# A change to a kernel

A Trainium2 kernel in raw Bass for eight cores. Each change is traced through the code before it is run; then its result is given, and at the end why.

## The inputs

The reference program's inputs, by name, type and shape, before any split over the cores:

~~~text
L0_attn_x: float32 [4, 2048, 256]
L0_attn_mask: bool [512, 512]
L0_attn_Wq: float32 [256, 256]
L0_attn_bq: float32 [256]
L0_attn_Wk: float32 [256, 256]
L0_attn_bk: float32 [256]
L0_attn_Wv: float32 [256, 256]
L0_attn_bv: float32 [256]
L0_attn_Wo: float32 [256, 256]
L0_attn_bo: float32 [256]
L0_ffn_w_gate: float32 [704, 256]
L0_ffn_w_up: float32 [704, 256]
L0_ffn_w_down: float32 [256, 704]
L0_c: float32 [4, 256]
L0_wmod: float32 [256, 1536]
~~~

## The kernel

This version passes the check below. Parts that the changes do not touch are left out, as marked.

~~~python
from contextlib import ExitStack
import concourse.bass as bass
from concourse import mybir
ALU = mybir.AluOpType
ACT = mybir.ActivationFunctionType
F32 = mybir.dt.float32
F32R = mybir.dt.float32r
AX_X = mybir.AxisListType.X
CORES = 8
P = 128
D = 256
COLUMNS = 17
DC = D // P
HEADS, DH = 16, 16
HPC = HEADS // DC
RG = 4
RW = P // RG
SETS = HEADS // RG
VE = DH + 1
FF = 704
FC = (FF + P - 1) // P
FL = FF - (FC - 1) * P
BLK = 16
SEQ = 2048
PAST = SEQ // 2 // P
OWN = SEQ // 2 // P
TILES = PAST + OWN
GT = 4
GW = GT * P
GROUPS = TILES // GT
LN_EPS = 1e-5
ATT_EPS = 1e-6
SIX = 1.0 / 6.0
TINY = 1e-12
ROUND_K = float(2 ** 22 - 4)
ROUND_C = float(2 ** 22 + 4)
TIE = 1.0 + 2.0 ** -22
HALF = FF // 2
UNITS = FC + 2 * DC
FFN_SLOT = TILES
FFN_LEAD = 4
GAIN_SLOT = 5
LAST_SLOT = FFN_SLOT + OWN + 3
SCALE_IN, DIVIDE_IN, ROUND_IN, FINISH_IN = ({k + lag: [k] for k in range(FC)} for lag in range(-1, 3))
for table, slots in ((SCALE_IN, (5, 6, 8, 9)), (DIVIDE_IN, (6, 7, 9, 10)), (ROUND_IN, (8, 9, 10, 11)), (FINISH_IN, (9, 10, 11, 12))):
    for k, slot in zip(range(FC, UNITS), slots):
        table[slot] = table.get(slot, []) + [k]
ABS_IN = dict(ROUND_IN)
WEIGHT_JOBS_IN = {4: [("gu", 0, 0, 0)], 5: [("gu", 0, 1, 0), ("gu", 0, 0, 1)], 6: [("gu", 0, 1, 1)], 7: [("gu", 1, 0, 0)],
                  8: [("gu", 1, 1, 0)], 9: [("gu", 1, 0, 1), ("gu", 1, 1, 1)], 11: [("wd", 0)], 13: [("wd", 1)], 14: [("wd", 2)]}
STATS_IN, NORM_IN = {0: 2, 1: 3}, {3: 2, 6: 3}
WARM_UP = 18
WEIGHT_JOBS = [job for s in sorted(WEIGHT_JOBS_IN) for job in WEIGHT_JOBS_IN[s]]
GU_JOBS = sum(job[0] == "gu" for job in WEIGHT_JOBS)
WD_JOBS = len(WEIGHT_JOBS) - GU_JOBS
def blocks(ap):
    return ap.rearrange("p (n b) -> p n b", b=BLK)
def per_block(ap, n):
    return ap.unsqueeze(2).broadcast_to([ap.shape[0], n, BLK])
def is_own(t):
    return PAST <= t < TILES
NO_JOBS = [[], [], [], []]
def front_jobs(s):
    g = s // GT + 1
    if g >= GROUPS:
        return None, NO_JOBS
    jobs = [[], [], ["xT0", "xT1"], []], [["q0"], [], ["q1", "k0"], ["k1"]], [["v0"], [], ["v1", "kt0"], ["kt1"]]
    return g, {1: jobs[0], 2: jobs[1] if g * GT >= PAST else NO_JOBS, 3: jobs[2] if g * GT >= PAST else NO_JOBS}.get(s % GT, NO_JOBS)
def work_banks():
    bank, turn = {}, 0
    start = [("mod",), ("front", 0, "xT0"), ("front", 0, "xT1")]
    late = {1: [("gain",)], 2: [("rows", 0)], 3: [("rows", 1)]}
    order = {-1: start}
    for s in range(TILES + 2):
        jobs = [("kv", s)] if s < PAST else []
        g, front = front_jobs(s)
        front = [[("front", g, j) for j in place] for place in front]
        jobs += front[0] + ([("mT", s - 2)] if is_own(s - 2) else []) + front[1] + front[2]
        jobs += ([("y", s - 2)] if is_own(s - 2) else []) + front[3]
        jobs += late.get(s, []) + [("weights",) + j for j in WEIGHT_JOBS_IN.get(s, [])]
        order[s] = jobs
    for s in sorted(order):
        common = (0, 1, 2, 3, 6, 7) if s < PAST - 1 else (6, 7)
        if s == PAST - 1:
            common, turn = (1, 2, 3, 0, 6, 7), 0
        for job in order[s]:
            bank[job] = common[turn % len(common)]
            turn += 1
    return order, bank
def adaln_block(nc, x_first, x_own, columns, kv_bias, rows_in, wqkvT, woT_in, w_gate, w_up, w_down, wmod, out):
    x_tiles = (x_first.rearrange("(s p) d -> p s d", p=P), x_own.rearrange("(s p) d -> p s d", p=P))
    out_tiles = out.rearrange("(s p) d -> p s d", p=P)
    JOBS, BANK = work_banks()
    with ExitStack() as ctx:
        prep = ExitStack()
        def sb(name, shape, dtype=F32, stack=ctx):
            return stack.enter_context(nc.sbuf_tensor(name, shape, dtype))
        def sem(name):
            return ctx.enter_context(nc.semaphore(name))
        X = sb("X", [P, OWN, D])
        guH, guL = (sb(n, [P, DC, 2 * FF], F32R) for n in ("guH", "guL"))
        wdH, wdL = (sb(n, [P, FC, D], F32R) for n in ("wdH", "wdL"))
        sb_row, cb_row = sb("sb_row", [P, D]), sb("cb_row", [P, D])
        rstd1, nmr1 = sb("rstd1", [P, OWN]), sb("nmr1", [P, OWN])
        ident = sb("ident", [P, P])
        mhalf = sb("mhalf", [P, GT])
        wqkv = sb("wqkv", [P, DC, 3 * D])
        woT = sb("woT", [P, DC, D])
        gabo = sb("gabo", [P, D])
        rows_sb = sb("rows_sb", [P, 2, D])
        bv_row, bo_row = rows_sb[:, 0, :], rows_sb[:, 1, :]
        small = sb("small", [P, COLUMNS])
        flag, parity, headmask, bqk, cT = (small[:, lo:hi] for lo, hi in ((0, 1), (1, 3), (3, 11), (11, 15), (15, 17)))
        bqk1, bqkn = sb("bqk1", [P, 4]), sb("bqkn", [P, 4])
        mod_f = sb("mod_f", [P, 4])
        causal = sb("causal", [P, P])
        minus_one = sb("minus_one", [P, 1])
        bnst, mv = sb("bnst", [P, GT, 6]), sb("mv", [P, GROUPS, GT, 2])
        var_eps, rstd, nmr = (sb(n, [P, GROUPS, GT]) for n in ("var_eps", "rstd", "nmr"))
        xn = sb("xn", [P, GT, D])
        hT = sb("hT", [P, 2, DC, GW])
        hqTH, hqTL = (sb(n, [P, 2, FC, P], F32R) for n in ("hqTH", "hqTL"))
        ex = sb("ex", [P, 2, GW])
        ek = sb("ek", [P, 2, D])
        phiT = sb("phiT", [P, 2, 4, GW])
        q_one = sb("q_one", [P, 2, DC, 2, P])
        ktok = sb("ktok", [P, 2, GT, D])
        vext = sb("vext", [P, 2, GT, HEADS, VE])
        sT = sb("sT", [P, 2, HEADS, P])
        state = sb("state", [P, 2, SETS, RG, RW])
        numT_sb = sb("numT_sb", [P, SETS, P])
        den, rden = sb("den", [P, HEADS]), sb("rden", [P, HEADS])
        merged = sb("merged", [P, 2, D])
        mergedT = sb("mergedT", [P, 2, DC, P])
        bnst1, mv1 = sb("bnst1", [P, 2, 6]), sb("mv1", [P, 2, 2])
        var_eps1 = sb("var_eps1", [P, 2])
        x_past = phiT[:].rearrange("p a c n -> p (a c n)")[:, 0:PAST * D].rearrange("p (t d) -> p t d", d=D)
        raw_gu = sb("raw_gu", [P, 2 * FC, D], stack=prep)
        raw_d = sb("raw_d", [P, DC, FF], stack=prep)
        wmod_sb = sb("wmod_sb", [P, DC, 6 * D], stack=prep)
        wo_raw = sb("wo_raw", [P, DC, D], stack=prep)
        siluT = sb("siluT", [P, DC], stack=prep)
        silu_rep = sb("silu_rep", [P, DC, P], stack=prep)
        brow = sb("brow", [2, 2 * D], stack=prep)
        ones, onesR = sb("ones", [2, P], stack=prep), sb("onesR", [2, P], F32R, prep)
        kvbH, kvb_rest = sb("kvbH", [2, 2 * D], F32R, prep), sb("kvb_rest", [2, 2 * D], stack=prep)
        kvb_parts = sb("kvb_parts", [2, 2 * D], F32R, prep)
        ga_row = sb("ga_row", [P, D], stack=prep)
        gains = sb("gains", [P, DC], stack=prep)
        qv, qa = (sb(n, [P, 2, 2 * D], stack=prep) for n in ("qv", "qa"))
        qs = sb("qs", [P, 2 * D], stack=prep)
        gu_whole = sb("gu_whole", [P, FF], stack=prep)
        gsign, gabs = sb("gsign", [P, D], stack=prep), sb("gabs", [P, D], stack=prep)
        amax, sclr, rcp, nsc = (sb(n, [P, UNITS, 2 * D // BLK], stack=prep) for n in ("amax", "sclr", "rcp", "nsc"))
        prep.close()
        NX, NH = D // BLK, FF // BLK
        FA = FC // 2
# ... lines 158 to 165 left out
        banks = ctx.enter_context(nc.psum_tensor("banks", [P, 8, 512], F32))
# ... lines 167 to 178 left out
        in_mod = [sem(f"in_mod{j}") for j in range(2)]
        names = """consts zeroed silu_ready bqk_ready onecol_ready mod_full mod_ready kvb_ready
            kvbH_ready kvb_step kvb_parts_ready gain_full gain_step gain_ready rows_full rows_ready gabo_step gabo_ready
            wo_ready absmax_ready scale_ready nsc_ready rcp_ready v_ready a_ready s_ready q_ready wq_ready
            weights_full weightsH_ready guL_ready wdL_ready""".split()
        W = {n: sem("w_" + n) for n in names}
# ... lines 185 to 189 left out
        S = {n: sem("att_" + n) for n in names}
        names = """xn xc h2 xmax xsc xnsc xr xv xa xs xqn xq xT xTH xTL gu sg h hmax hsc hnsc hr hv ha hs hqn hq hTa hTb
            hqTHa hqTHb hqTLa hqTLb y ysb out last_out pad""".split()
        F = {n: sem("f_" + n + "_ready") for n in names}
        stored = sem("stored")
        def after(engine, semaphore, count):
            if count > 0:
                engine.wait_ge(semaphore, count)
# ... lines 198 to 200 left out
        def weight_parts(job):
            if job[0] == "wd":
                k = 2 * job[1]
                if k + 2 < FC:
                    return "wd", [(P, 0, k), (P, D, k + 1)]
                return "wd", [(P, 0, k), (FL, D, k + 1)]
            _, m, kc, part = job
            w = 512 if part == 0 else FF - 512
            return "gu", (kc, m * FF + 512 * part, w)
        def last_of_part(n):
            return max([m + 1 for m in range(n) if WEIGHT_JOBS[m][3] == WEIGHT_JOBS[n][3]], default=0)
        def phi_of(t):
            return phiT[:, (t // GT) % 2, :, (t % GT) * P:(t % GT + 1) * P]
        def work(*job):
            return banks[:, BANK[job], :]
        def x_of(t):
            return X[:, t - PAST, :] if t >= PAST else x_past[:, t, :]
        QK = ("q0", "q1", "k0", "k1")
        def pieces(T):
            return ((0, FA * P), (FA * P, FF)) if T in (0, OWN - 1) else ((0, FF),)
        def made(T, piece=None):
            if T < 0:
                return 0
            return sum(len(pieces(t)) for t in range(T)) + (len(pieces(T)) if piece is None else piece + 1)
        block = ctx.enter_context(nc.Block())
        @block.sync
        def _(sp):
            def load_x(g):
                half, at = divmod(GT * g, PAST)
                target = (x_past, X)[half]
                sp.dma_start(target[:, at:at + GT, :], x_tiles[half][:, at:at + GT, :]).then_inc(in_x[g], 16)
            def load_gu(m, w):
                sp.dma_start(raw_gu[:, FC * m:FC * m + FC - 1, :],
                             w[0:(FC - 1) * P, :].rearrange("(j p) d -> p j d", p=P)).then_inc(in_gu[m], 16)
                sp.dma_start(raw_gu[0:FL, FC * m + FC - 1, :], w[(FC - 1) * P:FF, :]).then_inc(in_gu[m], 16)
# ... lines 236 to 248 left out
            for T in range(OWN):
                if T < OWN - 1:
                    sp.wait_ge(F["out"], T + 1)
                else:
                    sp.wait_ge(F["last_out"], 1)
                sp.dma_start(out_tiles[:, T, :], X[:, T, :]).then_inc(stored, 16)
            sp.wait_ge(stored, 16 * OWN)
        @block.gpsimd
        def _(pool):
            def constants():
                for m in range(2):
                    nc.gpsimd.memset(raw_gu[FL:P, FC * m + FC - 1, :], 0.0).then_inc(W["zeroed"], 1)
                pool.wait_ge(W["zeroed"], 2)
                nc.gpsimd.memset(ident[:], 0.0).then_inc(W["consts"], 1)
                nc.gpsimd.memset(causal[:], 1.0).then_inc(W["consts"], 1)
                nc.gpsimd.memset(mhalf[:], -0.5).then_inc(W["consts"], 1)
                nc.gpsimd.memset(ones[:], 1.0).then_inc(W["consts"], 1)
                nc.gpsimd.memset(minus_one[:], -1.0).then_inc(W["consts"], 1)
                nc.gpsimd.memset(state[:].rearrange("p a j r e -> p (a j r e)"), 0.0).then_inc(S["padded"], 1)
                pool.wait_ge(W["consts"], 5)
                nc.gpsimd.affine_select(out=ident[:], in_=ident[:], compare_op=ALU.not_equal, fill=1.0,
                                        base=0, pattern=[[-1, P]], channel_multiplier=1).then_inc(W["consts"], 1)
                nc.gpsimd.affine_select(out=causal[:], in_=causal[:], compare_op=ALU.is_ge, fill=0.0,
                                        base=0, pattern=[[1, P]], channel_multiplier=-1).then_inc(W["consts"], 1)
            def front_rstd(g):
                pool.wait_ge(S["ve_ready"], g + 1)
                nc.gpsimd.tensor_tensor(rstd[:, g], var_eps[:, g], mhalf[:], ALU.pow).then_inc(S["rstd_ready"], 1)
            def fp4_divide(k):
                n = width[k] // BLK
                pool.wait_ge(W["rcp_ready"], k + 1)
                after(pool, W["q_ready"], k - 1)
                nc.gpsimd.tensor_tensor(blocks(qv[:, k % 2, 0:width[k]]), blocks(units[k]),
                                        per_block(rcp[:, k, 0:n], n), ALU.mult).then_inc(W["v_ready"], 1)
# ... lines 282 to 295 left out
            def weights_low(job):
                n = WEIGHT_JOBS.index(job)
                kc, lo, w = weight_parts(job)[1]
                pool.wait_ge(W["weightsH_ready"], n + 1)
                nc.gpsimd.tensor_tensor(guL[:, kc, lo:lo + w], gu_whole[:, lo % FF:lo % FF + w], guH[:, kc, lo:lo + w],
                                        ALU.subtract).then_inc(W["guL_ready"], 1)
            def output_weights():
                pool.wait_ge(in_wo, 16)
                pool.wait_ge(in_rows, 16)
                pool.wait_ge(W["gabo_step"], 3)
                nc.gpsimd.tensor_tensor(woT[:], wo_raw[:], ga_row[:].unsqueeze(1).broadcast_to([P, DC, D]),
                                        ALU.mult).then_inc(W["wo_ready"], 1)
                nc.gpsimd.tensor_tensor(gabo[:], bo_row, ga_row[:], ALU.mult).then_inc(W["gabo_ready"], 1)
            def attention(s):
                if is_own(s):
                    u = s - PAST
                    b = sT[:, u % 2, HPC:HEADS]
                    pool.wait_ge(S["copyB_ready"], u + 1)
                    nc.gpsimd.affine_select(out=b, in_=b, compare_op=ALU.is_ge, fill=0.0, base=0,
                                            pattern=[[0, HPC], [1, P]], channel_multiplier=-1).then_inc(S["maskB_ready"], 1)
                if is_own(s - 3) and (s - 3) % 2:
                    n, two = (s - 3 - PAST) // 2 + 1, slice(s - 4 - PAST, s - 2 - PAST)
                    pool.wait_ge(S["var1_ready"], n)
                    nc.gpsimd.tensor_tensor(rstd1[:, two], var_eps1[:], mhalf[:, 0:2], ALU.pow).then_inc(S["rstd1_ready"], 1)
            def feed_forward(T):
                def there(ahead):
                    return 0 <= T + ahead < OWN
                if there(-3) and T - 3 < OWN - 1:
                    pool.wait_ge(F["ysb"], T - 2)
# ... lines 325 to 366 left out
            for s in range(-1, LAST_SLOT):
                for job in WEIGHT_JOBS_IN.get(s - 1, []):
                    if job[0] == "gu":
                        weights_low(job)
                if s >= 0:
                    attention(s)
                for k in FINISH_IN.get(s, []):
                    fp4_scale(k)
                for k in DIVIDE_IN.get(s, []):
                    fp4_divide(k)
                if s in STATS_IN:
                    front_rstd(STATS_IN[s])
                if s == GAIN_SLOT + 1:
                    output_weights()
                if is_own(s - 1):
                    pool.wait_ge(S["xn_ready"], (s - 1) // GT * GT + GT)
                    pool.wait_ge(W["gabo_ready"], 1)
                    nc.gpsimd.tensor_tensor(x_of(s - 1), x_of(s - 1), gabo[:], ALU.add).then_inc(S["xg_ready"], 1)
                if s >= FFN_SLOT - FFN_LEAD:
                    if s == FFN_SLOT - FFN_LEAD:
                        pool.wait_ge(S["kvproj_ready"], PAST)
                        pool.wait_ge(W["rows_ready"], 2)
                    if s == FFN_SLOT:
                        pool.wait_ge(W["guL_ready"], GU_JOBS)
                        pool.wait_ge(W["wdL_ready"], WD_JOBS)
                    feed_forward(s - FFN_SLOT)
        @block.scalar
        def _(act):
            def loads():
                act.dma_start(small[:], columns).then_inc(in_small, 16)
                act.dma_start(brow[:], kv_bias).then_inc(in_bias, 16)
            def condition():
                act.wait_ge(in_small, 16)
                nc.scalar.activation(siluT[:], cT, ACT.Silu).then_inc(W["silu_ready"], 1)
                nc.scalar.activation(silu_rep[:], cT.unsqueeze(2).broadcast_to([P, DC, P]), ACT.Silu).then_inc(W["silu_ready"], 1)
            def biases_high():
                act.wait_ge(W["kvb_ready"], 1)
                act.wait_ge(W["consts"], 5)
                nc.scalar.activation(kvbH[:], brow[:], ACT.Copy)
                nc.scalar.activation(onesR[:], ones[:], ACT.Copy).then_inc(W["kvbH_ready"], 1)
            def rows(n):
                act.wait_ge(W["rows_full"], n + 1)
                b = work("rows", n)
                if n == 0:
                    nc.scalar.activation(ga_row[:], b[:, 0:D], ACT.Copy)
                    nc.scalar.activation(sb_row[:], b[:, D:2 * D], ACT.Copy).then_inc(W["rows_ready"], 1)
                else:
                    nc.scalar.activation(cb_row[:], b[:, 0:D], ACT.Copy, bias=1.0).then_inc(W["rows_ready"], 1)
            def fp4_abs(k):
                act.wait_ge(W["v_ready"], k + 1)
                after(act, W["wq_ready"], k - 1)
                nc.scalar.activation(qa[:, k % 2, 0:width[k]], qv[:, k % 2, 0:width[k]], ACT.Abs,
                                     scale=ROUND_K).then_inc(W["a_ready"], 1)
            def weights_high(job):
                n = WEIGHT_JOBS.index(job)
                b = work("weights", *job)
                act.wait_ge(W["weights_full"], n + 1)
                kind, parts = weight_parts(job)
                if kind == "gu":
                    kc, lo, w = parts
                    after(act, W["guL_ready"], last_of_part(n))
                    nc.scalar.activation(guH[:, kc, lo:lo + w], b[:, 0:w], ACT.Copy)
                    last = nc.scalar.activation(gu_whole[:, lo % FF:lo % FF + w], b[:, 0:w], ACT.Copy)
                else:
                    for rows_, col, k in parts:
                        last = nc.scalar.activation(wdH[0:rows_, k, :], b[0:rows_, col:col + D], ACT.Copy)
                last.then_inc(W["weightsH_ready"], 1)
            def norm(g):
                act.wait_ge(S["nmr_ready"], g)
                act.wait_ge(in_x[g], 16)
                after(act, S["xT_ready"], 2 * g)
                for k in range(GT):
                    nc.scalar.activation(xn[:, k, :], x_of(GT * g + k), ACT.Identity, scale=rstd[:, g, k:k + 1],
                                         bias=nmr[:, g, k:k + 1]).then_inc(S["xn_ready"], 1)
            def modulate(g, ch):
                act.wait_ge(S["xT_ready"], 2 * g + ch + 1)
                if g == 0:
                    act.wait_ge(W["mod_ready"], 1)
                if g >= 2:
                    act.wait_ge(S["kvproj_ready"], GT * (g - 1))
                nc.scalar.activation(hT[:, g % 2, ch, :], work("front", g, f"xT{ch}"), ACT.Identity,
                                     scale=mod_f[:, 2 + ch:3 + ch], bias=mod_f[:, ch:ch + 1]).then_inc(S["hT_ready"], 1)
            def past_values(t):
                par, k = (t // GT) % 2, t % GT
                b = work("kv", t)
                act.wait_ge(S["kvproj_ready"], t + 1)
                after(act, S["kpast_ready"], t - 1)
                nc.scalar.activation(ek[:, t % 2, :], b[:, 0:D], ACT.Exp, bias=minus_one[:, 0:1])
                nc.scalar.activation(vext[:, par, k, :, 0:DH], b[:, D:2 * D].rearrange("p (h e) -> p h e", e=DH), ACT.Identity,
                                     scale=flag).then_inc(S["vpast_ready"], 1)
            def negative(g, j):
                n = 4 * (g - PAST // GT)
                act.wait_ge(S["qk_ready"], n + j + 1)
                if n + j == 0:
                    act.wait_ge(W["bqk_ready"], 1)
                after(act, S["phi_ready"], n - 1 + j)
                nc.scalar.activation(ex[:, j % 2, :], work("front", g, QK[j]), ACT.Relu,
                                     scale=-1.0, bias=bqkn[:, j:j + 1]).then_inc(S["negative_ready"], 1)
            def exponential(g, j):
                act.wait_ge(S["negative_ready"], 4 * (g - PAST // GT) + j + 1)
                nc.scalar.activation(ex[:, j % 2, :], ex[:, j % 2, :], ACT.Exp, scale=-1.0).then_inc(S["exp_ready"], 1)
            def queries_by_parity(t):
                u = t - PAST
                act.wait_ge(S["phi_ready"], 4 * (u // GT) + 4)
                after(act, S["score_ready"], u - 1)
                for e in range(2):
                    last = nc.scalar.activation(q_one[:, u % 2, :, e, :], phi_of(t)[:, 0:2, :], ACT.Identity, scale=parity[:, e:e + 1])
                last.then_inc(S["q_one_ready"], 1)
            def keys(g, j):
                act.wait_ge(S["kt_ready"], 2 * (g - PAST // GT) + j + 1)
                nc.scalar.activation(ktok[:, g % 2, 2 * j:2 * j + 2, :],
                                     work("front", g, f"kt{j}").rearrange("p (t d) -> p t d", t=2),
                                     ACT.Copy).then_inc(S["ktok_ready"], 1)
            def attention(s):
                g, jobs = front_jobs(s)
                jobs = sum(jobs, [])
                if s < PAST:
                    past_values(s)
                if is_own(s + 1):
                    queries_by_parity(s + 1)
                if s in NORM_IN:
                    norm(NORM_IN[s])
                if "q0" in jobs:
                    negative(g, 0)
                if is_own(s):
                    u = s - PAST
                    act.wait_ge(S["score_ready"], u + 1)
                    nc.scalar.activation(sT[:, u % 2, HPC:HEADS].rearrange("p h n -> p (h n)"),
                                         banks[:, 2:4].rearrange("p b n -> p (b n)"), ACT.Copy).then_inc(S["copyB_ready"], 1)
                if "q0" in jobs:
                    exponential(g, 0)
                if is_own(s - 2):
                    u = s - 2 - PAST
                    act.wait_ge(S["mT_ready"], u + 1)
                    nc.scalar.activation(mergedT[:, u % 2].rearrange("p c n -> p (c n)"), work("mT", s - 2)[:, 0:D],
                                         ACT.Copy).then_inc(S["mergedT_ready"], 1)
                if is_own(s - 1):
                    u = s - 1 - PAST
                    act.wait_ge(S["numT_ready"], u + 1)
                    after(act, S["numer_ready"], u)
                    nc.scalar.activation(numT_sb[:], numT, ACT.Copy).then_inc(S["numTsb_ready"], 1)
                if "xT0" in jobs:
                    modulate(g, 0)
                    modulate(g, 1)
                if "q0" in jobs:
                    for j in (1, 2, 3):
                        negative(g, j)
                        exponential(g, j)
                if "kt0" in jobs:
                    keys(g, 0)
                    keys(g, 1)
            def feed_forward(T):
                def there(ahead):
                    return 0 <= T + ahead < OWN
                if there(-3) and T - 3 < OWN - 1:
                    act.wait_ge(F["y"], T - 2)
                    after(act, F["out"], T - 3)
                    nc.scalar.activation(y_sb[:], y_ps, ACT.Copy).then_inc(F["ysb"], 1)
                if there(-2):
                    p, b = T % 2, hTb_ps[T % 2]
                    act.wait_ge(F["hTa"], T - 1)
                    after(act, F["y"], T - 3)
                    nc.scalar.activation(hqTH[:, p, 0:FA, :].rearrange("p c n -> p (c n)"), hTa_ps, ACT.Copy).then_inc(F["hqTHa"], 1)
                    act.wait_ge(F["hTb"], T - 1)
                    nc.scalar.activation(hqTH[:, p, FA:FC, :].rearrange("p c n -> p (c n)"), b, ACT.Copy).then_inc(F["hqTHb"], 1)
                if there(2):
                    act.wait_ge(F["xv"], T + 3)
                    after(act, F["xq"], T + 1)
                    nc.scalar.activation(xa[:, T % 2, :], xv[:, T % 2, :], ACT.Abs, scale=ROUND_K).then_inc(F["xa"], 1)
                if there(-1):
                    after(act, F["hTb"], T - 2)
                    for n, (lo, hi) in enumerate(pieces(T - 1)):
                        act.wait_ge(F["hv"], made(T - 1, n))
                        nc.scalar.activation(ha[:, (T - 1) % 2, lo:hi], hv[:, (T - 1) % 2, lo:hi], ACT.Abs,
                                             scale=ROUND_K).then_inc(F["ha"], 1)
                if there(0):
                    act.wait_ge(F["gu"], T + 1)
                    after(act, F["hv"], made(T - 2))
                    nc.scalar.activation(h[:, T % 2, :], gu_ps[T % 2][:, 0:FF], ACT.Silu).then_inc(F["sg"], 1)
                if there(1):
                    act.wait_ge(F["xT"], T + 2)
                    after(act, F["gu"], T)
                    nc.scalar.activation(xqTH[:, (T + 1) % 2], xT_ps[(T + 1) % 2], ACT.Copy).then_inc(F["xTH"], 1)
                if there(4):
                    act.wait_ge(S["nmr1_ready"], (T + 4) // 2 + 1)
                    after(act, F["xc"], T + 3)
                    nc.scalar.activation(f_xn[:, T % 2, :], X[:, T + 4, :], ACT.Identity, scale=rstd1[:, T + 4:T + 5],
                                         bias=nmr1[:, T + 4:T + 5]).then_inc(F["xn"], 1)
            loads()
            condition()
            biases_high()
            modulate(0, 0)
            norm(1)
            for s in range(-1, LAST_SLOT):
                for job in WEIGHT_JOBS_IN.get(s - 1, []):
                    weights_high(job)
                if s >= 0:
                    attention(s)
                if s in (3, 4):
                    rows(s - 3)
                for k in ABS_IN.get(s, []):
                    fp4_abs(k)
                if s >= FFN_SLOT - FFN_LEAD:
                    if s == FFN_SLOT - FFN_LEAD:
                        act.wait_ge(S["kvproj_ready"], PAST)
                        act.wait_ge(W["rows_ready"], 2)
                        act.wait_ge(W["wo_ready"], 1)
                    if s == FFN_SLOT:
                        act.wait_ge(W["guL_ready"], GU_JOBS)
                        act.wait_ge(W["wdL_ready"], WD_JOBS)
                    feed_forward(s - FFN_SLOT)
        @block.tensor
        def _(pe):
            emptied = [None] * 8
            def take(bank, until):
                if emptied[bank] is not None:
                    pe.wait_ge(*emptied[bank])
                emptied[bank] = until
                return banks[:, bank, :]
            def mod_columns(b, chunks):
                for n, j in enumerate(chunks):
                    for kc in range(DC):
                        last = nc.tensor.matmul(b[:, n:n + 1], wmod_sb[:, kc, j * P:(j + 1) * P], siluT[:, kc:kc + 1],
                                                start=(kc == 0), stop=(kc == DC - 1))
                return last
            def start_job(job):
                bank = BANK[job]
                if job[0] == "mod":
                    b = take(bank, (W["mod_ready"], 1))
                    pe.wait_ge(W["silu_ready"], 2)
                    pe.wait_ge(in_mod[0], 16)
                    mod_columns(b, range(4)).then_inc(W["mod_full"], 1)
                elif job[0] == "gain":
                    b = take(bank, (W["gain_ready"], 1))
                    pe.wait_ge(in_mod[1], 16)
                    mod_columns(b, (10, 11)).then_inc(W["gain_full"], 1)
                elif job[0] == "rows":
                    n = job[1]
                    b = take(bank, (W["rows_ready"], n + 1))
# ... lines 606 to 610 left out
            def weight_job(job):
                n = WEIGHT_JOBS.index(job[1:])
                b = take(BANK[job], (W["weightsH_ready"], n + 1) if n < GU_JOBS else (W["wdL_ready"], n - GU_JOBS + 1))
                if job[1] == "wd":
                    pe.wait_ge(W["wq_ready"], FC + DC if job[2] == 0 else UNITS)
                    for k in range(2):
                        f = 2 * job[2] + k
                        rows = P if f < FC - 1 else FL
                        for r in range(DC):
                            last = nc.tensor.transpose(b[0:rows, k * D + r * P:k * D + (r + 1) * P],
                                                       raw_d[:, r, f * P:f * P + rows], ident[:])
                else:
                    _, _, m, kc, part = job
                    for j in (range(4) if part == 0 else range(4, FC)):
                        rows = P if j < FC - 1 else FL
                        pe.wait_ge(W["wq_ready"], (FC * m + j) // 2 + 1)
                        col = (j - 4 * part) * P
                        last = nc.tensor.transpose(b[:, col:col + rows], raw_gu[0:rows, FC * m + j, kc * P:(kc + 1) * P],
                                                   ident[0:rows, 0:rows])
                last.then_inc(W["weights_full"], 1)
            def past_projection(t):
# ... lines 632 to 643 left out
            def front(g, job):
                bank, o = BANK[("front", g, job)], g - PAST // GT
                if job in ("xT0", "xT1"):
                    ch = int(job[2])
                    b = take(bank, (S["hT_ready"], 2 * g + (ch + 1 if g else DC)))
                    if g == 0:
                        pe.wait_ge(W["consts"], 7)
                    for k in range(GT):
                        pe.wait_ge(S["xn_ready"], GT * g + k + 1)
# ... lines 653 to 664 left out
                elif job in ("v0", "v1"):
# ... lines 666 to 672 left out
                    last.then_inc(S["v_full"], 1)
                else:
                    j = int(job[2])
                    b = take(bank, (S["ktok_ready"], 2 * o + j + 1))
# ... lines 677 to 682 left out
            def scores(t):
                for ch in range(DC):
                    for r in range(RG):
                        rows = slice(32 * r, 32 * r + 32)
                        last = nc.tensor.matmul(score[:, r, 2 * ch:2 * ch + 2, :].rearrange("p h n -> p (h n)"),
                                                phi_of(t)[rows, 2 + ch, :], q_one[rows, (t - PAST) % 2, ch].rearrange("p e n -> p (e n)"))
                last.then_inc(S["score_ready"], 1)
            def numerators(t):
# ... lines 691 to 708 left out
            def numerators_by_token(t):
                u = t - PAST
                b = banks[:, 4, :]
                pe.wait_ge(S["numTsb_ready"], u + 1)
                for j in range(SETS):
                    last = nc.tensor.transpose(b[:, j * P:(j + 1) * P], numT_sb[:, j, :], ident[:])
                last.then_inc(S["numer_ready"], 1)
# ... lines 716 to 729 left out
            def attention(s):
                g, jobs = front_jobs(s)
                own = is_own(s)
                if own:
                    u = s - PAST
                    for bank in (0, 1):
                        take(bank, (S["maskA_ready"], u + 1))
                    for bank in (2, 3):
                        take(bank, (S["copyB_ready"], u + 1))
                    pe.wait_ge(S["q_one_ready"], u + 1)
                    scores(s)
                if s < PAST:
                    past_projection(s)
                for job in jobs[0]:
                    front(g, job)
                if is_own(s - 2):
                    u2 = s - 2 - PAST
                    b = take(BANK[("mT", s - 2)], (S["mergedT_ready"], u2 + 1))
                    pe.wait_ge(S["merged_ready"], u2 + 1)
                    for ch in range(DC):
                        last = nc.tensor.transpose(b[:, ch * P:(ch + 1) * P], merged[:, u2 % 2, ch * P:(ch + 1) * P], ident[:])
                    last.then_inc(S["mT_ready"], 1)
                if is_own(s - 1):
                    numerators(s - 1)
                for job in jobs[1] + jobs[2]:
                    front(g, job)
                if 1 <= s < TILES:
                    add_state(s - 1)
                if is_own(s - 2):
                    b = take(BANK[("y", s - 2)], (S["x1_ready"], u2 + 1))
                    pe.wait_ge(S["mergedT_ready"], u2 + 1)
                    if u2 == 0:
                        pe.wait_ge(W["wo_ready"], 1)
                    for ch in range(DC):
                        last = nc.tensor.matmul(b[:, 0:D], mergedT[:, u2 % 2, ch, :], woT[:, ch, :],
                                                start=(ch == 0), stop=(ch == DC - 1))
                    last.then_inc(S["y_ready"], 1)
                if is_own(s - 1):
                    numerators_by_token(s - 1)
                for job in jobs[3]:
                    front(g, job)
            def feed_forward(T):
                def there(ahead):
                    return 0 <= T + ahead < OWN
                if there(0):
                    p = T % 2
# ... lines 776 to 801 left out
                if there(-2):
# ... lines 803 to 808 left out
                    for n, (a, w, f) in enumerate(products):
                        rows = P if f < FC - 1 else FL
                        if f == FA and a is hqTH and w is wdH:
                            pe.wait_ge(F["hqTLb"], T - 1)
                        last = nc.tensor.matmul(y_ps, a[0:rows, p, f, :], w[0:rows, f, :],
                                                start=(n == 0), stop=(n == len(products) - 1))
                    last.then_inc(F["y"], 1)
                if there(-1):
# ... lines 817 to 829 left out
                    last.then_inc(F["hTb"], 1)
            pe.wait_ge(W["consts"], 7)
            for _ in range(WARM_UP):
                nc.tensor.matmul(banks[:, 7, 0:P], ident[:], causal[:], start=True, stop=True)
            for job in JOBS[-1]:
                if job[0] == "front":
                    front(0, job[2])
                else:
                    start_job(job)
            for s in range(0, LAST_SLOT):
                attention(s)
                for job in JOBS.get(s, []):
                    if job[0] in ("gain", "rows"):
                        start_job(job)
                    if job[0] == "weights":
# ... lines 845 to 850 left out
        def _(dve):
            def modulation():
                b = work("mod")
                dve.wait_ge(W["mod_full"], 1)
                nc.vector.tensor_copy(mod_f[:, 0:2], b[:, 0:2])
                nc.vector.tensor_scalar(mod_f[:, 2:4], b[:, 2:4], 1.0, None, ALU.add).then_inc(W["mod_ready"], 1)
            def biases():
                dve.wait_ge(in_bias, 16)
                nc.vector.tensor_scalar(brow[:, 0:D], brow[:, 0:D], 1.0, None, ALU.add).then_inc(W["kvb_ready"], 1)
                dve.wait_ge(in_small, 16)
                nc.vector.tensor_scalar(bqk1[:], bqk, 1.0, None, ALU.add)
                nc.vector.tensor_scalar(bqkn[:], bqk, -1.0, None, ALU.mult).then_inc(W["bqk_ready"], 1)
                nc.vector.tensor_copy(vext[:, :, :, :, DH:VE].rearrange("p a t h e -> p (a t) (h e)"),
                                      flag.unsqueeze(1).broadcast_to([P, 2 * GT, HEADS])).then_inc(W["onecol_ready"], 1)
            def biases_low():
                dve.wait_ge(W["kvbH_ready"], 1)
                dve.wait_ge(W["consts"], 7)
                nc.vector.tensor_tensor(kvb_rest[:], brow[:], kvbH[:], ALU.subtract).then_inc(W["kvb_step"], 1)
                dve.wait_ge(W["kvb_step"], 1)
                nc.vector.tensor_scalar(brow[:], kvbH[:], ident[0:2, 0:1], None, ALU.mult).then_inc(W["kvb_step"], 1)
                dve.wait_ge(W["kvb_step"], 2)
                nc.vector.scalar_tensor_tensor(out=kvb_parts[:], in0=kvb_rest[:], scalar=ident[0:2, 1:2], in1=brow[:],
                                               op0=ALU.mult, op1=ALU.add).then_inc(W["kvb_parts_ready"], 1)
            def guarded(g, w, step, done, first):
                nc.vector.tensor_scalar(gsign[:, 0:w], g, 0.0, 2.0, ALU.is_ge, ALU.mult)
                nc.vector.tensor_scalar(gabs[:, 0:w], g, -1.0, 0.25, ALU.mult, ALU.max).then_inc(step, 1)
                dve.wait_ge(step, first + 1)
                nc.vector.tensor_tensor(gabs[:, 0:w], gabs[:, 0:w], g, ALU.max).then_inc(step, 1)
                dve.wait_ge(step, first + 2)
                nc.vector.scalar_tensor_tensor(out=g, in0=gsign[:, 0:w], scalar=-1.0, in1=gabs[:, 0:w],
                                               op0=ALU.add, op1=ALU.mult).then_inc(done, 1)
            def gain_columns():
                dve.wait_ge(W["gain_full"], 1)
                nc.vector.tensor_copy(gains[:], work("gain")[:, 0:DC]).then_inc(W["gain_step"], 1)
                dve.wait_ge(W["gain_step"], 1)
                guarded(gains[:], DC, W["gain_step"], W["gain_ready"], 1)
            def gain_row():
                dve.wait_ge(W["rows_ready"], 1)
                dve.wait_ge(W["gain_ready"], 1)
                guarded(ga_row[:], D, W["gabo_step"], W["gabo_step"], 0)
            def fp4_scales(k):
                n = width[k] // BLK
                if k in (0, FC // 2):
                    dve.wait_ge(in_gu[k // (FC // 2)], 16 * 2)
                    dve.wait_ge(W["zeroed"], 2)
                if k == FC:
                    dve.wait_ge(in_d, 16)
                nc.vector.tensor_reduce(amax[:, k, 0:n], blocks(units[k]), axis=AX_X, op=ALU.max,
                                        apply_absolute_value=True).then_inc(W["absmax_ready"], 1)
                dve.wait_ge(W["absmax_ready"], k + 1)
                nc.vector.tensor_scalar(sclr[:, k, 0:n], amax[:, k, 0:n], SIX * TIE, TINY, ALU.mult, ALU.max).then_inc(W["scale_ready"], 1)
                dve.wait_ge(W["scale_ready"], k + 1)
                nc.vector.reciprocal(rcp[:, k, 0:n], sclr[:, k, 0:n]).then_inc(W["rcp_ready"], 1)
# ... lines 904 to 912 left out
            def weights_low(job):
                n = WEIGHT_JOBS.index(job)
                b = work("weights", *job)
                dve.wait_ge(W["weightsH_ready"], n + 1)
                for rows, col, k in weight_parts(job)[1]:
                    last = nc.vector.tensor_tensor(wdL[0:rows, k, :], b[0:rows, col:col + D], wdH[0:rows, k, :], ALU.subtract)
                last.then_inc(W["wdL_ready"], 1)
            def stats(g):
                dve.wait_ge(in_x[g], 16)
                after(dve, S["stats_ready"], g)
                for k in range(GT):
                    nc.vector.bn_stats(bnst[:, k, :], x_of(GT * g + k)).then_inc(S["bn_ready"], 1)
                dve.wait_ge(S["bn_ready"], 4 * g + 4)
                for k in range(GT):
                    last = nc.vector.bn_aggr(mv[:, g, k, :], bnst[:, k, :])
                last.then_inc(S["stats_ready"], 1)
                dve.wait_ge(S["stats_ready"], g + 1)
                nc.vector.tensor_scalar(var_eps[:, g], mv[:, g, :, 1], LN_EPS, None, ALU.add).then_inc(S["ve_ready"], 1)
            def norm_shift(g):
                dve.wait_ge(S["rstd_ready"], g + 1)
                nc.vector.scalar_tensor_tensor(out=nmr[:, g], in0=mv[:, g, :, 0], scalar=-1.0, in1=rstd[:, g],
                                               op0=ALU.mult, op1=ALU.mult).then_inc(S["nmr_ready"], 1)
            def first_norm():
                dve.wait_ge(S["rstd_ready"], 1)
                for k in range(GT):
                    nc.vector.tensor_scalar(xn[:, k, :], x_of(k), mv[:, 0, k, 0:1], rstd[:, 0, k:k + 1], ALU.subtract,
                                            ALU.mult).then_inc(S["xn_ready"], 1)
            def first_modulate():
                dve.wait_ge(S["xT_ready"], 2)
                dve.wait_ge(W["mod_ready"], 1)
                nc.vector.tensor_scalar(hT[:, 0, 1, :], work("front", 0, "xT1"), mod_f[:, 3:4], mod_f[:, 1:2], ALU.mult,
                                        ALU.add).then_inc(S["hT_ready"], 1)
            def past_keys(t):
                par, k = (t // GT) % 2, t % GT
                dve.wait_ge(S["vpast_ready"], t + 1)
                nc.vector.scalar_tensor_tensor(out=ktok[:, par, k, :], in0=work("kv", t)[:, 0:D], scalar=1.0,
                                               in1=ek[:, t % 2, :], op0=ALU.max, op1=ALU.min).then_inc(S["kpast_ready"], 1)
            def phi(g, j):
                n = 4 * (g - PAST // GT) + j + 1
                dve.wait_ge(S["exp_ready"], n)
                if n == 1:
                    dve.wait_ge(S["xn_ready"], PAST)
                nc.vector.scalar_tensor_tensor(out=phiT[:, g % 2, j, :], in0=work("front", g, QK[j]),
                                               scalar=bqk1[:, j:j + 1], in1=ex[:, j % 2, :],
                                               op0=ALU.add, op1=ALU.max).then_inc(S["phi_ready"], 1)
# ... lines 958 to 969 left out
            def attention(s):
                g, jobs = front_jobs(s)
                jobs = sum(jobs, [])
                if is_own(s):
                    u = s - PAST
# ... lines 975 to 977 left out
                if s < PAST:
                    past_keys(s)
                if "q0" in jobs:
                    phi(g, 0)
                if "v0" in jobs:
                    values(g, 0)
                if "q1" in jobs:
                    phi(g, 1)
                    phi(g, 2)
                if "v1" in jobs:
                    values(g, 1)
                if is_own(s):
# ... lines 990 to 1003 left out
                if is_own(s - 1):
# ... lines 1005 to 1010 left out
                    nc.vector.tensor_tensor(merged[:, o % 2, :].rearrange("p (h e) -> p h e", e=DH), numer[:, :, 0:DH],
                                            rden[:].unsqueeze(2).broadcast_to([P, HEADS, DH]), ALU.mult).then_inc(S["merged_ready"], 1)
                if "k1" in jobs:
                    phi(g, 3)
                if is_own(s - 2):
# ... lines 1016 to 1030 left out
            def feed_forward(T):
                def there(ahead):
                    return 0 <= T + ahead < OWN
                if T - 3 == OWN - 1:
                    dve.wait_ge(F["y"], T - 2)
# ... lines 1036 to 1058 left out
                if there(3):
                    dve.wait_ge(F["xmax"], T + 4)
                    nc.vector.tensor_scalar(xsc[:, u, :], xmax[:, u, :], SIX * TIE, TINY, ALU.mult, ALU.max).then_inc(F["xsc"], 1)
                parts = list(enumerate(pieces(T - 1))) if there(-1) else [(0, None)]
                for n, columns_ in parts:
                    if there(-1):
# ... lines 1065 to 1067 left out
                        nc.vector.scalar_tensor_tensor(out=hs[:, lo:hi], in0=ha[:, p, lo:hi], scalar=ROUND_C, in1=hv[:, p, lo:hi],
                                                       op0=ALU.max, op1=ALU.add).then_inc(F["hs"], 1)
                    if there(3) and n == 0:
                        dve.wait_ge(F["xsc"], T + 4)
                        nc.vector.reciprocal(xr[:, u, :], xsc[:, u, :]).then_inc(F["xr"], 1)
                    if there(-1):
                        dve.wait_ge(F["hs"], made(T - 1, n))
                        nc.vector.scalar_tensor_tensor(out=ha[:, p, lo:hi], in0=ha[:, p, lo:hi], scalar=ROUND_C, in1=hs[:, lo:hi],
                                                       op0=ALU.max, op1=ALU.subtract).then_inc(F["hqn"], 1)
                if there(0):
                    t = T % 4
                    for n, (lo, hi) in enumerate(pieces(T)):
                        m, of_blocks = made(T, n), slice(lo // BLK, hi // BLK)
                        dve.wait_ge(F["sg"], T + 1)
                        nc.vector.tensor_tensor(h[:, T % 2, lo:hi], h[:, T % 2, lo:hi], gu_ps[T % 2][:, FF + lo:FF + hi],
                                                ALU.mult).then_inc(F["h"], 1)
                        if there(1) and hi == FF:
                            dve.wait_ge(F["xTH"], T + 2)
                            nc.vector.tensor_tensor(xqTL[:, (T + 1) % 2], xT_ps[(T + 1) % 2], xqTH[:, (T + 1) % 2],
                                                    ALU.subtract).then_inc(F["xTL"], 1)
                        dve.wait_ge(F["h"], m)
                        nc.vector.tensor_reduce(hmax[:, t, of_blocks], blocks(h[:, T % 2, lo:hi]), axis=AX_X, op=ALU.max,
                                                apply_absolute_value=True).then_inc(F["hmax"], 1)
                        dve.wait_ge(F["hmax"], m)
                        nc.vector.tensor_scalar(hsc[:, t, of_blocks], hmax[:, t, of_blocks], SIX * TIE, TINY, ALU.mult,
                                                ALU.max).then_inc(F["hsc"], 1)
                        dve.wait_ge(F["hsc"], m)
                        nc.vector.reciprocal(hr[:, t, of_blocks], hsc[:, t, of_blocks]).then_inc(F["hr"], 1)
                elif there(1):
                    dve.wait_ge(F["xTH"], T + 2)
                    nc.vector.tensor_tensor(xqTL[:, (T + 1) % 2], xT_ps[(T + 1) % 2], xqTH[:, (T + 1) % 2],
                                            ALU.subtract).then_inc(F["xTL"], 1)
            def fp4_steps(s):
                for k in ROUND_IN.get(s, []):
                    fp4_round(k)
                for k in SCALE_IN.get(s, []):
                    fp4_scales(k)
            stats(0)
            first_norm()
            biases()
            modulation()
            first_modulate()
            biases_low()
            stats(1)
            norm_shift(1)
            for s in range(-1, LAST_SLOT):
                for job in WEIGHT_JOBS_IN.get(s - 1, []):
                    if job[0] == "wd":
                        weights_low(job)
                if s >= 0:
                    attention(s)
                if s == 2:
                    gain_columns()
                if s == GAIN_SLOT:
                    gain_row()
                if s - 1 in STATS_IN:
                    norm_shift(STATS_IN[s - 1])
                fp4_steps(s)
                if s in STATS_IN:
                    stats(STATS_IN[s])
                if s >= FFN_SLOT - FFN_LEAD:
                    if s == FFN_SLOT - FFN_LEAD:
                        dve.wait_ge(S["kvproj_ready"], PAST)
                        dve.wait_ge(W["wo_ready"], 1)
                    if s == FFN_SLOT:
                        dve.wait_ge(W["guL_ready"], GU_JOBS)
                        dve.wait_ge(W["wdL_ready"], WD_JOBS)
                    feed_forward(s - FFN_SLOT)
def kernel(**inputs):
    import numpy as np
    import concourse.bacc as bacc
    from concourse.bass_utils import run_bass_kernel_spmd
    a = {name.replace("L0_", ""): np.asarray(value) for name, value in inputs.items()}
    x, c = a["attn_x"], a["c"]
    half = x.shape[1] // 2
    shared = {
        "kv_bias": np.ascontiguousarray(np.broadcast_to(np.concatenate([a["attn_bk"], a["attn_bv"]]), (2, 2 * D))),
        "rows_in": np.ascontiguousarray(np.broadcast_to(np.concatenate([a["attn_bv"], a["attn_bo"]]), (P, 2 * D))),
        "wqkvT": np.ascontiguousarray(np.concatenate([a["attn_Wq"].T, a["attn_Wk"].T, a["attn_Wv"].T], axis=1)),
        "woT_in": np.ascontiguousarray(a["attn_Wo"].T),
        "w_gate": a["ffn_w_gate"], "w_up": a["ffn_w_up"], "w_down": a["ffn_w_down"], "wmod": a["wmod"],
    }
    head = np.arange(P) // DH
    shape_columns = np.concatenate([head[:, None] % 2 == np.arange(2), head[:, None] == np.arange(HPC)], axis=1).astype(np.float32)
    bias_columns = np.concatenate([a["attn_bq"].reshape(DC, P).T, a["attn_bk"].reshape(DC, P).T], axis=1)
    maps = []
    for core in range(CORES):
        b, second = divmod(core, 2)
        columns = np.concatenate([np.full((P, 1), second, np.float32), shape_columns, bias_columns, c[b].reshape(DC, P).T], axis=1)
        maps.append(dict(shared, x_first=np.ascontiguousarray(x[b, :half]),
                         x_own=np.ascontiguousarray(x[b, second * half:(second + 1) * half]), columns=columns))
    nc = bacc.Bacc("TRN2", target_bir_lowering=False, num_devices=1, dynamic_dma_scratch_size=1024)
    arg = {n: nc.dram_tensor(n, a.shape, mybir.dt.from_np(a.dtype), kind="ExternalInput").ap() for n, a in maps[0].items()}
    out = nc.dram_tensor("out", (half, x.shape[2]), F32, kind="ExternalOutput").ap()
    adaln_block(nc, *(arg[n] for n in ("x_first", "x_own", "columns", "kv_bias", "rows_in", "wqkvT", "woT_in", "w_gate", "w_up",
                                       "w_down", "wmod")), out)
    res = run_bass_kernel_spmd(nc, maps, core_ids=list(range(CORES)))
    return np.stack([np.concatenate([res.results[2 * b]["out"], res.results[2 * b + 1]["out"]]) for b in range(x.shape[0])])
~~~

## The check

Each version is built for the chip and then run in the instruction-level simulator with its race detector on. The run must end, and the outputs must be finite and agree with the reference within bounds. A version can fail by a data race, a semaphore race, a deadlock, NaN or inf, wrong values, a read of memory that it has not written, or a refusal by the build. The simulator fills memory that was never written with NaN and refuses most reads of bytes that still belong to an earlier tile. The race detector takes semaphore waits and drains, with what follows from them, as order. Queue order serves between TensorE's matmuls and transposes, except in the row-tile case below; on another engine it does not order a compute instruction's write after an earlier compute instruction's read, whatever the distance. It also counts as data races, when nothing orders them, two engines on one PSUM bank and 32-partition quadrant, reads included; two matmuls from different row tiles of one tiling mode into one bank and quadrant; and two Pool instructions in which different Q7 cores both read or both write the same 16 partitions, the cores being counted from each operand's start partition. A wait on an engine's compute instruction covers its earlier compute instructions. Most reads of SBUF or PSUM bytes last written under another tensor's name are refused, padding included.

## Change 1, to the kernel above

~~~diff
--- before.py
+++ after.py
@@ -39,7 +39,7 @@
 UNITS = FC + 2 * DC
 FFN_SLOT = TILES
 FFN_LEAD = 4
-GAIN_SLOT = 5
+GAIN_SLOT = 6
 LAST_SLOT = FFN_SLOT + OWN + 3
 SCALE_IN, DIVIDE_IN, ROUND_IN, FINISH_IN = ({k + lag: [k] for k in range(FC)} for lag in range(-1, 3))
 for table, slots in ((SCALE_IN, (5, 6, 8, 9)), (DIVIDE_IN, (6, 7, 9, 10)), (ROUND_IN, (8, 9, 10, 11)), (FINISH_IN, (9, 10, 11, 12))):
@@ -48,8 +48,8 @@
 ABS_IN = dict(ROUND_IN)
 WEIGHT_JOBS_IN = {4: [("gu", 0, 0, 0)], 5: [("gu", 0, 1, 0), ("gu", 0, 0, 1)], 6: [("gu", 0, 1, 1)], 7: [("gu", 1, 0, 0)],
                   8: [("gu", 1, 1, 0)], 9: [("gu", 1, 0, 1), ("gu", 1, 1, 1)], 11: [("wd", 0)], 13: [("wd", 1)], 14: [("wd", 2)]}
-STATS_IN, NORM_IN = {0: 2, 1: 3}, {3: 2, 6: 3}
-WARM_UP = 18
+STATS_IN, NORM_IN = {0: 2, 1: 3}, {0: 1, 3: 2, 6: 3}
+WARM_UP = 14
 WEIGHT_JOBS = [job for s in sorted(WEIGHT_JOBS_IN) for job in WEIGHT_JOBS_IN[s]]
 GU_JOBS = sum(job[0] == "gu" for job in WEIGHT_JOBS)
 WD_JOBS = len(WEIGHT_JOBS) - GU_JOBS
@@ -65,11 +65,13 @@
     if g >= GROUPS:
         return None, NO_JOBS
     jobs = [[], [], ["xT0", "xT1"], []], [["q0"], [], ["q1", "k0"], ["k1"]], [["v0"], [], ["v1", "kt0"], ["kt1"]]
+    if g < PAST // GT:
+        return g, jobs[0] if s % GT == 2 else NO_JOBS
     return g, {1: jobs[0], 2: jobs[1] if g * GT >= PAST else NO_JOBS, 3: jobs[2] if g * GT >= PAST else NO_JOBS}.get(s % GT, NO_JOBS)
 def work_banks():
     bank, turn = {}, 0
     start = [("mod",), ("front", 0, "xT0"), ("front", 0, "xT1")]
-    late = {1: [("gain",)], 2: [("rows", 0)], 3: [("rows", 1)]}
+    late = {3: [("gain",)], 4: [("rows", 0)], 5: [("rows", 1)]}
     order = {-1: start}
     for s in range(TILES + 2):
         jobs = [("kv", s)] if s < PAST else []
@@ -114,7 +116,7 @@
         bqk1, bqkn = sb("bqk1", [P, 4]), sb("bqkn", [P, 4])
         mod_f = sb("mod_f", [P, 4])
         causal = sb("causal", [P, P])
-        minus_one = sb("minus_one", [P, 1])
+        minus_one, early = sb("minus_one", [P, 1]), sb("early", [P, 1])
         bnst, mv = sb("bnst", [P, GT, 6]), sb("mv", [P, GROUPS, GT, 2])
         var_eps, rstd, nmr = (sb(n, [P, GROUPS, GT]) for n in ("var_eps", "rstd", "nmr"))
         xn = sb("xn", [P, GT, D])
@@ -404,6 +406,9 @@
                 act.wait_ge(W["consts"], 5)
                 nc.scalar.activation(kvbH[:], brow[:], ACT.Copy)
                 nc.scalar.activation(onesR[:], ones[:], ACT.Copy).then_inc(W["kvbH_ready"], 1)
+            def exponential_ahead():
+                act.wait_ge(W["consts"], 5)
+                nc.scalar.activation(early[:], minus_one[:], ACT.Exp)
             def rows(n):
                 act.wait_ge(W["rows_full"], n + 1)
                 b = work("rows", n)
@@ -556,14 +561,14 @@
             condition()
             biases_high()
             modulate(0, 0)
-            norm(1)
+            exponential_ahead()
             for s in range(-1, LAST_SLOT):
                 for job in WEIGHT_JOBS_IN.get(s - 1, []):
                     weights_high(job)
+                if s in (5, 6):
+                    rows(s - 5)
                 if s >= 0:
                     attention(s)
-                if s in (3, 4):
-                    rows(s - 3)
                 for k in ABS_IN.get(s, []):
                     fp4_abs(k)
                 if s >= FFN_SLOT - FFN_LEAD:
@@ -1103,21 +1108,22 @@
                 for k in SCALE_IN.get(s, []):
                     fp4_scales(k)
             stats(0)
+            biases()
             first_norm()
-            biases()
             modulation()
             first_modulate()
             biases_low()
             stats(1)
-            norm_shift(1)
             for s in range(-1, LAST_SLOT):
                 for job in WEIGHT_JOBS_IN.get(s - 1, []):
                     if job[0] == "wd":
                         weights_low(job)
+                if s == 0:
+                    norm_shift(1)
+                if s == 4:
+                    gain_columns()
                 if s >= 0:
                     attention(s)
-                if s == 2:
-                    gain_columns()
                 if s == GAIN_SLOT:
                     gain_row()
                 if s - 1 in STATS_IN:
~~~

### Trace

1. Hunks in order.
- `GAIN_SLOT` 5→6: `gain_row` on Vector, and `output_weights` on Pool at slot 7.
- `NORM_IN` gains `0: 1`. `WARM_UP` 18→14 (bank 7).
- `front_jobs`: for g<2 the transposes go from s%4==1 to s%4==2.
- `late`: gain, rows0 and rows1 go to slots 3, 4 and 5, so the `BANK` rotation shifts.
- New `early` [P,1]. `exponential_ahead` replaces the pre-loop `norm(1)`.
- `rows` runs on Scalar at slots 5 and 6, ahead of `attention`.
- `biases()` goes before `first_norm()`. `norm_shift(1)` goes to slot 0 and `gain_columns()` to slot 4, both before `attention`.

2. Which banks result? `common` has six banks for s<7.
- Start: mod 0, xT0 1, xT1 2.
- s=0: kv0 3. s=1: kv1 6.
- s=2: kv2 7, g1 xT0 0, g1 xT1 1.
- s=3: kv3 2, gain 3.
- s=4: kv4 6, rows0 7, gu000 0.
- s=5: kv5 1, g2 xT0 2, g2 xT1 3, rows1 6, gu010 7, gu001 0.
- s=6: kv6 1, q0 2, q1 3, k0 6, k1 7, gu011 0.
- s=7: `turn` resets, so kv7 1, v0 2, v1 3, kt0 0, kt1 6, gu100 7. Later slots are as before.

The jobs in `JOBS` and the calls in tensor `attention` follow the same order. `take` keeps the last releaser per bank dynamically, so each printed take waits on the bank's true previous user.

3. Can the early releases deadlock? g1 xT0 takes bank 0 and waits `mod_ready` 1, raised before the Vector loop. g1 xT1 takes bank 1 and waits `hT_ready` 2, from `modulate(0,0)` and `first_modulate`. kv3 on bank 2 waits the same value. The gain job on bank 3 waits for kv0 to be emptied. The release semaphore of kv is in the left-out `past_projection`; its printed reader finishes with `kpast_ready` 1 in slot 0.

4. Does `norm(1)` in slot 0 get its inputs? Scalar runs `past_values(0)` first, waiting `kvproj_ready` 1, which does not need group 1. Then `act.wait_ge(S["nmr_ready"], g)` wants 1. Vector's `norm_shift(1)` comes before its `attention(0)` and waits `rstd_ready` 2, which follows from `ve_ready` 2 raised by the pre-loop `stats(1)`. The Pool call of `front_rstd(1)` is left out. The Vector wait is no earlier than before relative to `stats(1)`, so nothing is asked sooner. The count stays right: `norm_shift(2)` gives 2 in slot 1 and `norm(2)` wants 2 in slot 3. `xn` is free because `norm(1)` waits `xT_ready` 2. This closes.

5. Do the later transposes starve anything? In slot 2 the tensor queue waits `xn_ready` 5..8, raised by Scalar in slot 0. Scalar's slot 2 sees "xT0" and runs `modulate(1,0)` and `modulate(1,1)` on `xT_ready` 3 and 4. Tile 4 needs `hT[:,1]` only in slot 4. `norm(2)` in slot 3 waits `xT_ready` 4, raised in slot 2. Could an `hT_ready` increment of group 1 stand in for group 0's in the wait for 2? `modulate(1,0)` needs `xT_ready` 3, and the tensor queue's g1 xT1 take has its own wait for 2 on bank 1 after xT0. However, xT0 alone yields `xT_ready` 3.

6. Correction of the doubt left in step 5. Between the start and g1 xT0, `past_projection(0)` must have read `hT` of group 0 in both chunks, and `norm(1)` itself follows `past_values(0)`, hence `kvproj_ready` 1. The projection's own wait lines are left out, but `first_modulate` precedes `norm_shift(1)` on Vector, and `norm_shift(1)` waits a `rstd_ready` value that follows `stats(1)`'s later completions. A wait on an engine's compute instruction covers its earlier compute instructions, so `nmr_ready` 1 already orders `first_modulate`'s increment before `norm(1)`, and so before `modulate(1,0)`. No false meeting remains.

7. Gain path. gain fills after `attention(3)`. Vector's `gain_columns` at the top of slot 4 waits `gain_full` 1, and nothing printed in tensor slot 3 needs Vector slot 4. g2 xT1 takes bank 3 in slot 5 on `gain_ready` 1, raised in slot 4. `gain_row` in slot 6 waits `rows_ready` 1 and `gain_ready` 1, so reuse of `gsign` and `gabs` is ordered by the second wait.

8. Rows path. rows0 fills at the end of tensor slot 4. Scalar at the top of slot 5 first runs `weights_high` for gu000, whose transposes come after rows0 and need `wq_ready` at most 2 (units 0 and 1, finished by Pool by slot 3). Then `rows(0)` runs. gu010 takes bank 7 on `rows_ready` 1: met. rows1 fills in slot 5. Scalar's slot 6 runs `weights_high` for gu010 (it needs `guL_ready` 1, from Pool at the top of slot 5) and gu001, then `rows(1)`. k0 takes bank 6 in tensor slot 6 on `rows_ready` 2, which needs only tensor work of slot 5. k1 on bank 7 waits `weightsH_ready` 2, also met there. gu011 on bank 0 waits 3, and kt0 waits 4 at the top of Scalar slot 7. No cycle. The body of the rows job is partly left out.

9. `output_weights` in Pool slot 7 waits `gabo_step` 3, from Vector slot 6, whose `attention(6)` needs Scalar slot 6 and tensor slot 6. None of these wait for Pool slot 7. Consumers come later: `gabo_ready` in slot 9, `wo_ready` at u2=0 in slot 10, and the reuse of the prep bytes from slot 12, behind `wo_ready` and `rows_ready` 2.

10. `x_past` shares bytes with `phiT`. The first `phi` is in slot 6 and waits `xn_ready` 8, which covers both `first_norm` and the moved `norm(1)`. The statistics reads are covered by the `bn_ready` waits.

11. `biases()` first: it waits only `in_bias` and `in_small`, issued at the head of the Scalar queue. `first_norm` keeps its `rstd_ready` wait. The `kvb_ready` count is unchanged.

12. `exponential_ahead`: `minus_one` is the fifth consts memset, and the two selects start only after 5, so the wait for 5 means all five. `early` is written and never read; its one fp32 column is a legal SBUF operand. It holds 4 bytes per partition, small growth, and the full space total rests partly on left-out lines.

13. Warm-up writes bank 7 without `take`. kv2 is now the next user, on the same engine, and MATMULs complete in program order, as the Trainium skill's TensorE page states. No engine reads the warm-up result. Fourteen matmuls instead of eighteen changes time only.

14. Weighing. No fault was met. The riskiest new access is `norm(1)` writing `xn` and reading `nmr` inside the loop, closed by its waits on `nmr_ready` 1 and `xT_ready` 2. The second is k0 reusing bank 6 behind `rows_ready` 2. What remains open is only in left-out lines. The forecast is that the version passes.

Verdict before the run: it passes the check (chance of passing: 86 in 100).

### Result

The version passed the check. It also gave the right result on a Trainium2 chip.

## Why change 1 passed

A near version deadlocked:

~~~text
DeadlockException: Deadlock detected!
simulate(): machine quiescent with 33 timeline(s) still parked — deadlock:
  Core 0: ACT waits for PE, PE waits for ACT.
  Core 0: ACT is stuck at I-550 (EventSemaphore, just before kernel.py:468): att_qk_ready (Sem158) 
~~~

From that version to this one:

~~~diff
--- before.py
+++ after.py
@@ -566,8 +566,8 @@
                 for job in WEIGHT_JOBS_IN.get(s - 1, []):
                     weights_high(job)
+                if s in (5, 6):
+                    rows(s - 5)
                 if s >= 0:
                     attention(s)
-                if s in (5, 6):
-                    rows(s - 5)
                 for k in ABS_IN.get(s, []):
                     fp4_abs(k)
@@ -1121,8 +1121,8 @@
                 if s == 0:
                     norm_shift(1)
+                if s == 4:
+                    gain_columns()
                 if s >= 0:
                     attention(s)
-                if s == 4:
-                    gain_columns()
                 if s == GAIN_SLOT:
                     gain_row()
~~~

The place that could most easily break is the reuse of bank 6. Rotation gives `("rows", 1)` bank 6 in slot 5 and `k0` of group 2 bank 6 in slot 6. The tensor queue's `take` before `k0` therefore waits `rows_ready` 2.

Only `rows(1)` on Scalar raises that count. It keeps ahead of the need because `if s in (5, 6): rows(s - 5)` stands before `attention(s)`. Its inputs come from tensor work of slot 5 and earlier.

In the near version `rows(s - 5)` followed `attention(s)`. Scalar in slot 6 then entered `negative(g, 2)`, which needs `qk_ready` 3 from `k0`. The tensor engine could not start `k0` without `rows_ready` 2, which Scalar would raise only after that call.

The message says this: ACT waits for PE, PE waits for ACT, with ACT stuck on `att_qk_ready`. That the parked call is j = 2 is likely; the message gives no count. The rule comes from the code: an in-order queue must raise a bank's release before it waits for work by the bank's next user.

The moved `gain_columns()` closes no such loop. Bank 3 passes from gain to group 2's `xT1` in slot 5, and Vector's `attention(4)` waits for nothing that follows it.

The trace in hindsight. The forecast was right. Steps 1, 2 and 8 decided it: step 2 put `rows1` and `k0` on bank 6, step 1 noted that `rows` runs ahead of `attention`, and step 8 saw that `k0` waits for `rows_ready` 2 and that this count needs only tensor work of slot 5. Recounted: turn 16 and turn 22 both give bank 6; `gabo_step` reaches 3; the first `phi` waits `xn_ready` 8. Step 14 ranks `norm(1)` first and this reuse second, while the near run shows that the reuse was the tight one. Steps 3, 4, 6 and 8 leaned on left-out lines (the release of kv banks, the Pool call `front_rstd(1)`, the waits of `past_projection`, the rows job). The passing run settles these doubts for the simulator, and the chip run gave the right result.

To carry over. When jobs move between slots and share rotating PSUM banks, recompute the rotation. For each reused bank, check that the releasing engine empties it before its own queue waits for the next user's result.
